# A change to a kernel

A Trainium2 kernel in Tile. Each change is traced through the code before it is run; then its result is given, and at the end why.

## The inputs

From the reference program:

~~~python
kernel_name = 'mk_xattn_ffn_d2_seqx_r8_22d154'
~~~

The reference program's inputs, by name, type and shape:

~~~text
x: float32 [32, 56, 256]
ctx_2048: float32 [32, 1500, 256]
mask_BxS2_bk0: bool [32, 1500]
L0_xattn_decay: float32 []
L0_xattn_W_in: float32 [256, 256]
L0_xattn_b_in: float32 [256]
L0_xattn_W_out: float32 [256, 256]
L0_xattn_b_out: float32 [256]
L0_xattn_gamma: float32 [256]
L0_xattn_beta: float32 [256]
L0_ffn_gate_w: float32 [16, 256]
L0_ffn_w_gate: float32 [16, 176, 256]
L0_ffn_w_up: float32 [16, 176, 256]
L0_ffn_w_down: float32 [16, 256, 176]
L1_ffn_gate_w: float32 [2, 256]
L1_ffn_w_gate: float32 [2, 1024, 256]
L1_ffn_w_up: float32 [2, 1024, 256]
L1_ffn_w_down: float32 [2, 256, 1024]
~~~

## The kernel

This version passes the check below. Lines that stand in the diff are not repeated here, as marked.

~~~python
from contextlib import ExitStack
import concourse.bass as bass
import concourse.tile as tile
from concourse import mybir
from concourse.masks import make_identity
# ... lines 6 to 11 stand in the diff
PSUM = bass.MemoryType.PSUM
DRAM = bass.MemoryType.DRAM
P = 128
B, S, D, T = 32, 56, 256, 1500
KD = D // P
NP = B // 2
GP = 4
NG = NP // GP
TOK = 2 * S
GT = GP * TOK
TA = 11
TM = P * TA
# ... lines 24 to 32 stand in the diff
@with_exitstack
def xattn_ffn_kernel(
    ctx: ExitStack,
    tc: tile.TileContext,
    x: bass.AP,
    cx: bass.AP,
    mask: bass.AP,
    decay: bass.AP,
    w_in: bass.AP,
    b_in: bass.AP,
    w_out: bass.AP,
    b_out: bass.AP,
    gamma: bass.AP,
    beta: bass.AP,
    gw0: bass.AP,
    wg0: bass.AP,
    wu0: bass.AP,
    wd0: bass.AP,
    gw1: bass.AP,
    wg1: bass.AP,
    wu1: bass.AP,
    wd1: bass.AP,
    out: bass.AP,
):
    nc = tc.nc
    V, A, PE, G = nc.vector, nc.scalar, nc.tensor, nc.gpsimd
# ... lines 59 to 83 stand in the diff
            out=c[:, 0:TA, :], in_=cx[b, 0:TM, :].rearrange("(p j) d -> p j d", j=TA)
        )
        nc.sync.dma_start(out=c[0:TR, TA, :], in_=cx[b, TM:T, :])
        return c
    def chunk(j):
        return P if j < TA else TR
    def norm_scales(src, n):
        st = small.tile([P, GP, 6], F32, tag="st", name="st")
        mv = small.tile([P, GP, 2], F32, tag="mv", name="mv")
        rs = small.tile([P, GP], F32, tag="rs", name="rs")
        for q in range(n):
            V.bn_stats(out=st[:, q, :], in_=src[:, q, :])
            V.bn_aggr(out=mv[:, q, :], in_=st[:, q, :])
        A.activation(rs[:, :n], mv[:, :n, 1], AF.Sqrt, bias=eps)
        V.reciprocal(rs[:, :n], rs[:, :n])
        return mv, rs
    def norm(dst, src, n):
        mv, rs = norm_scales(src, n)
        for q in range(n):
            V.tensor_scalar(
# ... lines 104 to 116 stand in the diff
                kd[:, 1:2], kd[:, 0:1], -1.0, kd[:, 0:1], ALU.mult, ALU.min
            )
            A.activation(kd[:, 1:2], kd[:, 1:2], AF.Exp)
            V.tensor_scalar(kd[:, 2:3], kd[:, 1:2], 1.0, None, ALU.add)
            V.reciprocal(kd[:, 2:3], kd[:, 2:3])
            V.tensor_scalar(kd[:, 3:4], kd[:, 0:1], 0.0, kd[:, 1:2], ALU.is_ge, ALU.max)
            V.tensor_tensor(kd[:, 3:4], kd[:, 3:4], kd[:, 2:3], ALU.mult)
            crow = p1.tile([1, T], F32, name="crow")
            V.tensor_tensor_scan(
                crow, kd[:, 3:4].to_broadcast([1, T]), ones[0:1, 0:1].to_broadcast([1, T]), 0.0,
                ALU.mult, ALU.add,
            )
            ccol = p1.tile([P, NCH], F32, name="ccol")
            xv = x.rearrange("(p h) s d -> h s p d", h=2)
            for h in range(2):
                nc.scalar.dma_start(out=xr[64 * h : 64 * h + S, :, :], in_=xv[h])
            nc.scalar.dma_start(out=gw0_sb, in_=gw0)
            nc.scalar.dma_start(out=gw1_sb, in_=gw1)
            win_sb = p1.tile([P, KD, D], F32, name="win_sb")
            wout_sb = p1.tile([P, KD, D], F32, name="wout_sb")
            bin_sb = p1.tile([P, KD], F32, name="bin_sb")
            bout_sb = p1.tile([1, D], F32, name="bout_sb")
            gam = p1.tile([P, D], F32, name="gam")
            bet = p1.tile([P, D], F32, name="bet")
            nc.scalar.dma_start(out=win_sb, in_=w_in)
            nc.scalar.dma_start(out=wout_sb, in_=w_out)
            nc.scalar.dma_start(out=bin_sb, in_=b_in)
            nc.scalar.dma_start(out=bout_sb, in_=b_out)
            nc.scalar.dma_start(out=gam, in_=gamma.partition_broadcast(P))
            nc.scalar.dma_start(out=bet, in_=beta.partition_broadcast(P))
            cz = p1.tile([P, NCH, 2 * B - 1], F32, name="cz")
            G.memset(cz, 0.0)
            cr = ps.tile([P, 512], F32, tag="ps", name="cr")
            crv = crow[:, TR:T].rearrange("o (p j) -> o j p", j=TA)
            for j in range(TA):
                PE.matmul(
                    cr[:, j : j + 1], lhsT=crv[:, j, :], rhs=ones[0:1, 0:1], start=True, stop=True
                )
            PE.matmul(
                cr[0:TR, TA : TA + 1], lhsT=crow[:, 0:TR], rhs=ones[0:1, 0:1],
                start=True, stop=True,
            )
            V.tensor_copy(ccol[:, 0:TA], cr[:, 0:TA])
            V.tensor_copy(ccol[0:TR, TA : TA + 1], cr[0:TR, TA : TA + 1])
            cf = ps.tile([P, 512], F32, tag="ps", name="cf")
            PE.matmul(cf[:, 0:TA], lhsT=flip, rhs=ccol[:, 0:TA], start=True, stop=True)
            for j in range(TA):
                V.tensor_copy(cz[:, j, B - 1 : B], cf[:, TA - 1 - j : TA - j])
            cg = ps.tile([P, 512], F32, tag="ps", name="cg")
            PE.matmul(
                cg[0:TR, 0:1], lhsT=flip[0:TR, P - TR : P], rhs=ccol[0:TR, TA : TA + 1],
                start=True, stop=True,
            )
# ... lines 170 to 181 stand in the diff
                        r = chunk(j)
                        PE.matmul(
                            acc[32 * g : 32 * g + 32, :],
                            lhsT=cz[0:r, j, B - 1 - b : 2 * B - 1 - b],
                            rhs=c[0:r, j, :],
# ... lines 187 to 193 stand in the diff
                for p in range(GP * g, GP * g + GP):
# ... lines 195 to 203 stand in the diff
            PE.matmul(cp[:, 0:1], lhsT=ones, rhs=cs, start=True, stop=True)
            call = p1.tile([P, 1], F32, name="call")
            V.tensor_copy(call, cp[:, 0:1])
            bcol = p1.tile([P, KD], F32, name="bcol")
            V.tensor_scalar(bcol, bin_sb, call, 1.0 / T, ALU.mult, ALU.mult)
            acc_sb = p1.tile([P, D], F32, name="acc_sb")
            V.tensor_copy(acc_sb, acc)
            sp = ps.tile([P, 512], F32, tag="ps", name="sp")
            for k in range(KD):
                PE.matmul(
                    sp[:, k * B : (k + 1) * B], lhsT=acc_sb[:, k * P : (k + 1) * P], rhs=sel4,
                    start=True, stop=True,
                )
            s_sb = p1.tile([P, KD, B], F32, name="s_sb")
            V.tensor_copy(s_sb.rearrange("p k b -> p (k b)"), sp[:, 0 : KD * B])
            hp = ps.tile([P, 512], F32, tag="ps", name="hp")
            h_sb = p1.tile([P, KD, B], F32, name="h_sb")
            for e in range(KD):
                for k in range(KD):
                    PE.matmul(
                        hp[:, e * B : (e + 1) * B],
                        lhsT=win_sb[:, k, e * P : (e + 1) * P], rhs=s_sb[:, k, :],
                        start=(k == 0), stop=(k == KD - 1),
                    )
            for e in range(KD):
                V.tensor_scalar(
                    h_sb[:, e, :], hp[:, e * B : (e + 1) * B], 1.0 / T, bcol[:, e : e + 1],
                    ALU.mult, ALU.add,
                )
            mp = ps.tile([P, 512], F32, tag="ps", name="mp")
            for k in range(KD):
                PE.matmul(
                    mp[0:B, 0:D], lhsT=h_sb[:, k, :], rhs=wout_sb[:, k, :],
                    start=(k == 0), stop=False,
                )
            PE.matmul(mp[0:B, 0:D], lhsT=ones[0:1, 0:B], rhs=bout_sb, start=False, stop=True)
            m_sb = p1.tile([B, D], F32, name="m_sb")
            V.tensor_copy(m_sb, mp[0:B, 0:D])
            for g in range(NG):
# ... lines 243 to 397 stand in the diff
                        )
                    p = GP * g + q
                    A.copy(
# ... lines 401 to 413 stand in the diff
    ) as ctp, tc.tile_pool(name="at2", bufs=2) as at2, tc.tile_pool(
        name="at_tr", bufs=2, space=PSUM
    ) as ptr, tc.tile_pool(name="at_sc", bufs=3, space=PSUM) as psc, tc.tile_pool(
        name="at_pt", bufs=2, space=PSUM
    ) as ppt, tc.tile_pool(name="at_o", bufs=1, space=PSUM) as po:
        def transposed(b):
            c = ctxs[b]
            cT = ctp.tile([P, KD, T], F32, tag="cT", name="cT")
            for k in range(KD):
                for n in range(3):
                    tp = ptr.tile([P, 512], F32, tag="tr", name="tp")
                    for jj in range(4):
                        r = chunk(4 * n + jj)
                        PE.transpose(
                            tp[:, jj * P : jj * P + r],
                            c[0:r, 4 * n + jj, k * P : (k + 1) * P],
                            ident[0:r, 0:r],
                        )
                    dst = cT[:, k, 512 * n : 512 * n + widths[n]]
                    if n == 1:
                        V.tensor_copy(dst, tp[:, 0 : widths[n]])
                    else:
                        A.copy(dst, tp[:, 0 : widths[n]])
            return cT
        def mask_terms(p):
            mu = at.tile([P, T], U8, tag="mu", name="mu")
            for h in range(2):
                nc.sync.dma_start(
                    out=mu[64 * h : 64 * h + 64, :], in_=mask[2 * p + h, :].partition_broadcast(64)
                )
            mf = at2.tile([P, T], F32, tag="mf", name="mf")
            G.tensor_scalar(
                mf[:, 0:TM].rearrange("q (j p) -> q j p", p=P),
                mu[:, 0:TM].rearrange("q (p j) -> q j p", j=TA),
                -1.0, BIG, ALU.add, ALU.mult,
            )
            G.tensor_scalar(mf[:, TM:T], mu[:, TM:T], -1.0, BIG, ALU.add, ALU.mult)
            return mf
        def scores(p, cTs, mf):
            sc = at2.tile([P, T], F32, tag="sc", name="sc")
            mx3 = small.tile([P, 4], F32, tag="mx3", name="mx3")
            for n in range(3):
                w = widths[n]
                cols = slice(512 * n, 512 * n + w)
                sp = psc.tile([P, 512], F32, tag="sp", name="sp")
                for k in range(KD):
                    for h in range(2):
                        PE.matmul(
                            sp[64 * h : 64 * h + 64, 0:w],
                            lhsT=xnp[:, k, p * P + 64 * h : p * P + 64 * h + 64],
                            rhs=cTs[h][:, k, cols],
                            start=(k == 0), stop=(k == KD - 1),
                        )
                V.tensor_tensor_reduce(
                    out=sc[:, cols], in0=sp[:, 0:w], in1=mf[:, cols], scale=1.0,
                    scalar=-3.0e38, op0=ALU.add, op1=ALU.max, accum_out=mx3[:, n : n + 1],
                )
            V.tensor_reduce(mx3[:, 3:4], mx3[:, 0:3], AX.X, ALU.max)
            return sc, mx3
        def attend(p, sc, mx3):
            nb = small.tile([P, 3], F32, tag="nb", name="nb")
            V.tensor_scalar(nb[:, 0:1], mx3[:, 3:4], -ISC, None, ALU.mult)
            A.activation(sc, sc, AF.Exp, bias=nb[:, 0:1], scale=ISC, accum_out=nb[:, 1:2])
            V.reciprocal(nb[:, 1:2], nb[:, 1:2])
            V.tensor_scalar(nb[:, 2:3], mx3[:, 3:4], -0.5 * BIG, None, ALU.is_gt)
            V.tensor_tensor(nb[:, 2:3], nb[:, 2:3], nb[:, 1:2], ALU.mult)
            pT = at.tile([P, NCH, P], F32, tag="pT", name="pT")
            for n in range(3):
                tp = ppt.tile([P, 512], F32, tag="pt", name="tp")
                for jj in range(4):
                    j = 4 * n + jj
                    r = chunk(j)
                    PE.transpose(
                        tp[0:r, jj * P : (jj + 1) * P], sc[:, j * P : j * P + r], ident
                    )
                full = 4 if n < 2 else 3
                V.tensor_copy(
                    pT[:, 4 * n : 4 * n + full, :].rearrange("p j c -> p (j c)"),
                    tp[:, 0 : full * P],
                )
                if full < 4:
                    V.tensor_copy(pT[0:TR, TA, :], tp[0:TR, 3 * P : 4 * P])
            op = po.tile([P, D], F32, tag="op", name="op")
            for j in range(NCH):
                r = chunk(j)
                for h in range(2):
                    PE.matmul(
                        op[64 * h : 64 * h + 64, :],
                        lhsT=pT[0:r, j, 64 * h : 64 * h + 64],
                        rhs=ctxs[2 * p + h][0:r, j, :],
                        start=(j == 0), stop=(j == NCH - 1),
                    )
            V.scalar_tensor_tensor(
                xr[:, p, :], op, nb[:, 2:3], xr[:, p, :], ALU.mult, ALU.add
            )
        mf = mask_terms(0)
        cTs = [transposed(0), transposed(1)]
        for p in range(NP):
            sc, mx3 = scores(p, cTs, mf)
            if p + 1 < NP:
                mf = mask_terms(p + 1)
                cTs = [transposed(2 * p + 2), transposed(2 * p + 3)]
            attend(p, sc, mx3)
            for h in range(2):
                del ctxs[2 * p + h]
# ... lines 519 to 562 stand in the diff
    import numpy as np
    import concourse.bacc as bacc
    from concourse.bass_utils import run_bass_kernel_spmd
    a = {k: np.asarray(v) for k, v in inputs.items()}
    def up(w, n):
        return _halves(w.reshape(n, D).T)
    def down(w, n):
        return w.transpose(0, 2, 1).reshape(n // P, P, D).transpose(1, 0, 2)
    feeds = [
        ("x", a["x"]),
        ("cx", a["ctx_2048"]),
        ("mask", a["mask_BxS2_bk0"]),
        ("decay", a["L0_xattn_decay"].reshape(1, 1)),
        ("w_in", _halves(a["L0_xattn_W_in"].T)),
        ("b_in", a["L0_xattn_b_in"].reshape(KD, P).T),
        ("w_out", _halves(a["L0_xattn_W_out"].T)),
        ("b_out", a["L0_xattn_b_out"].reshape(1, D)),
        ("gamma", a["L0_xattn_gamma"]),
        ("beta", a["L0_xattn_beta"]),
        ("gw0", _halves(a["L0_ffn_gate_w"].T)),
        ("wg0", up(a["L0_ffn_w_gate"], E0 * F0)),
        ("wu0", up(a["L0_ffn_w_up"], E0 * F0)),
        ("wd0", down(a["L0_ffn_w_down"], E0 * F0)),
        ("gw1", _halves(a["L1_ffn_gate_w"].T)),
        ("wg1", up(a["L1_ffn_w_gate"], E1 * F1)),
        ("wu1", up(a["L1_ffn_w_up"], E1 * F1)),
        ("wd1", down(a["L1_ffn_w_down"], E1 * F1)),
    ]
    nc = bacc.Bacc("TRN2", target_bir_lowering=False, num_devices=1)
    arrays, args = {}, []
    for name, v in feeds:
        v = np.ascontiguousarray(v)
        arrays[f"in_{name}"] = v
        args.append(
            nc.dram_tensor(
                f"in_{name}", v.shape, mybir.dt.from_np(v.dtype), kind="ExternalInput"
            ).ap()
        )
    args.append(nc.dram_tensor("out_0", (B, S, D), F32, kind="ExternalOutput").ap())
    with tile.TileContext(nc) as tc:
        xattn_ffn_kernel(tc, *args)
    r = run_bass_kernel_spmd(nc, [arrays], core_ids=[0])
    return r.results[0]["out_0"]
~~~

## The check

Each version is built for the chip and then run in the instruction-level simulator with its race detector on. The run must end, and the outputs must be finite and agree with the reference within bounds. A version can fail by a data race, a semaphore race, a deadlock, NaN or inf, wrong values, a read of memory that it has not written, or a refusal by the build. The simulator fills memory that was never written with NaN and refuses most reads of bytes that still belong to an earlier tile. Tile gives a tile its slot at its first write; tiles of one tag take their slots in the order in which the code first writes them, while other ready work may be reordered; a deadlock over slots is found when the kernel is built.

## Change 1, to the kernel above

~~~diff
--- before.py
+++ after.py
@@ -6,6 +6,7 @@
 from concourse._compat import with_exitstack
 F32 = mybir.dt.float32
 U8 = mybir.dt.uint8
+I32 = mybir.dt.int32
 AF = mybir.ActivationFunctionType
 ALU = mybir.AluOpType
 AX = mybir.AxisListType
@@ -24,9 +25,14 @@
 TR = T - TM
 NCH = TA + 1
 E0, F0, K0 = 16, 176, 6
-NF0 = E0 * F0 // P
-E1, F1 = 2, 1024
-NF1 = E1 * F1 // P
+E1, F1, K1 = 2, 1024, 1
+NQ1 = 4
+H0 = F0 // 2
+H1 = F1 // NQ1 // 2
+W0 = 2 * KD * F0 + 2 * D
+W1 = 2 * KD * (F1 // NQ1) + 2 * D
+NB0 = (B * S * K0 + E0 * (P - 1)) // P
+NB1 = (B * S * K1 + E1 * (P - 1)) // P
 EPS = 1e-5
 BIG = 1e30
 ISC = 1.0 / 16.0
@@ -59,25 +65,34 @@
     const = ctx.enter_context(tc.tile_pool(name="const", bufs=1))
     small = ctx.enter_context(tc.tile_pool(name="small", bufs=3))
     rows = ctx.enter_context(tc.tile_pool(name="rows", bufs=2))
+    allrows = ctx.enter_context(tc.tile_pool(name="allrows", bufs=1))
     cpool = ctx.enter_context(tc.tile_pool(name="ctx", bufs=4))
     dram = ctx.enter_context(tc.tile_pool(name="scratch", bufs=1, space=DRAM))
     ident = const.tile([P, P], F32, name="ident")
     make_identity(nc, ident)
-    flip = const.tile([P, P], F32, name="flip")
-    G.memset(flip, 0.0)
-    G.affine_select(
-        out=flip, in_=flip, compare_op=ALU.not_equal, fill=1.0,
-        base=-(P - 1), pattern=[[1, P]], channel_multiplier=1,
-    )
     ones = const.tile([P, P], F32, name="ones")
     G.memset(ones, 1.0)
+    zero = const.tile([P, D], F32, name="zero")
+    G.memset(zero, 0.0)
     eps = const.tile([P, 1], F32, name="eps")
     G.memset(eps, EPS)
+    before = const.tile([P, P], F32, name="before")
+    G.memset(before, 1.0)
+    G.affine_select(
+        out=before, in_=before, compare_op=ALU.is_gt, fill=0.0,
+        base=0, pattern=[[1, P]], channel_multiplier=-1,
+    )
+    valid = const.tile([P, 1], F32, name="valid")
+    V.tensor_reduce(
+        valid, ident.rearrange("p (h s) -> p h s", s=64)[:, :, 0:S], AX.XY, ALU.add
+    )
+    row = const.tile([P, 1], F32, name="row")
+    V.tensor_reduce(row, before, AX.X, ALU.add)
+    V.tensor_scalar(row, row, -1.0, float(P - 1), ALU.mult, ALU.add)
     xr = const.tile([P, NP, D], F32, name="xr")
     G.memset(xr, 0.0)
     gw0_sb = const.tile([P, KD, E0], F32, name="gw0_sb")
     gw1_sb = const.tile([P, KD, E1], F32, name="gw1_sb")
-    xnp = const.tile([P, KD, NP * P], F32, name="xnp")
     def load_ctx(b):
         c = cpool.tile([P, NCH, D], F32, tag="ctx", name=f"ctx{b}")
         nc.sync.dma_start(
@@ -104,13 +119,217 @@
                 dst[:, q, :], src[:, q, :], mv[:, q, 0:1], rs[:, q : q + 1],
                 ALU.subtract, ALU.mult,
             )
+    def normed_rows(pool, tiles):
+        xn = pool.tile([P, len(tiles), D], F32, tag="all", name="xn")
+        for g in range(0, len(tiles), GP):
+            norm(xn[:, g : g + GP, :], xr[:, tiles[g] : tiles[g] + GP, :], GP)
+        return xn
+    def gate_probs(rt, ptr, pl, xn, n, gw, ne):
+        lp = pl.tile([P, 512], F32, tag="gu", name="lp")
+        for q in range(n):
+            tp = ptr.tile([P, 512], F32, tag="tr", name="tp")
+            for k in range(KD):
+                PE.transpose(tp[:, k * P : (k + 1) * P], xn[:, q, k * P : (k + 1) * P], ident)
+            xT = rows.tile([P, KD * P], F32, tag="xT", name="xT")
+            A.copy(xT, tp[:, 0 : KD * P])
+            for k in range(KD):
+                PE.matmul(
+                    lp[:, q * ne : (q + 1) * ne], lhsT=xT[:, k * P : (k + 1) * P],
+                    rhs=gw[:, k, :], start=(k == 0), stop=(k == KD - 1),
+                )
+        lv = lp[:, 0 : n * ne].rearrange("p (q e) -> p q e", e=ne)
+        mx = rt.tile([P, n], F32, name="mx")
+        V.tensor_reduce(mx, lv, AX.X, ALU.max)
+        pr = rt.tile([P, n, ne + 2], F32, name="pr")
+        V.memset(pr[:, :, ne : ne + 2], -1.0)
+        pv = pr[:, :, 0:ne]
+        V.tensor_tensor(pv, lv, mx.unsqueeze(2).to_broadcast([P, n, ne]), ALU.subtract)
+        A.activation(pv, pv, AF.Exp)
+        V.tensor_reduce(mx, pv, AX.X, ALU.add)
+        V.reciprocal(mx, mx)
+        V.tensor_tensor(pv, pv, mx.unsqueeze(2).to_broadcast([P, n, ne]), ALU.mult)
+        return pr
+    def places(rt, pl, sel, n, ne, kk, nb, wcols):
+        sf = sel.rearrange("p q e -> p (q e)")
+        rk = pl.tile([P, 512], F32, tag="gu", name="rk")
+        PE.matmul(rk[:, 0 : n * ne], lhsT=before, rhs=sf, start=True, stop=True)
+        tot = pl.tile([P, 512], F32, tag="gu", name="tot")
+        PE.matmul(tot[:, 0 : n * ne], lhsT=ones, rhs=sf, start=True, stop=True)
+        cnt = rt.tile([P, ne, n], F32, name="cnt")
+        V.tensor_copy(cnt, tot[:, 0 : n * ne].rearrange("p (q e) -> p e q", e=ne))
+        keep = rt.tile([P, ne, n], F32, name="keep")
+        G.memset(keep, 1.0)
+        G.memset(keep[:, :, 0:1], 0.0)
+        upto = rt.tile([P, ne, n], F32, name="upto")
+        V.tensor_tensor_scan(
+            upto.rearrange("p e q -> p (e q)"), keep.rearrange("p e q -> p (e q)"),
+            cnt.rearrange("p e q -> p (e q)"), 0.0, ALU.mult, ALU.add,
+        )
+        bi = rt.tile([P, ne], I32, name="bi")
+        V.tensor_scalar(bi, upto[:, :, n - 1], float(P - 1), None, ALU.add)
+        V.tensor_scalar(bi, bi, 7, None, ALU.logical_shift_right)
+        nbe = rt.tile([P, ne], F32, name="nbe")
+        V.tensor_copy(nbe, bi)
+        bend = rt.tile([P, ne], F32, name="bend")
+        V.tensor_tensor_scan(bend, ones[:, 0:ne], nbe, 0.0, ALU.mult, ALU.add)
+        first = rt.tile([P, ne], F32, name="first")
+        V.tensor_tensor(first, bend, nbe, ALU.subtract)
+        V.tensor_scalar(first, first, float(P), 1.0, ALU.mult, ALU.add)
+        V.tensor_tensor(upto, upto, cnt, ALU.subtract)
+        V.tensor_tensor(upto, upto, first.unsqueeze(2).to_broadcast([P, ne, n]), ALU.add)
+        pos = rt.tile([P, n, ne], F32, name="pos")
+        V.tensor_tensor(
+            pos, rk[:, 0 : n * ne].rearrange("p (q e) -> p q e", e=ne),
+            upto.rearrange("p e q -> p q e"), ALU.add,
+        )
+        V.tensor_tensor(pos, pos, sel, ALU.mult)
+        if kk > 1:
+            top = rt.tile([P, n, 8], F32, name="top")
+            for q in range(n):
+                V.max(out=top[:, q, :], in_=pos[:, q, :])
+            top = top[:, :, 0:kk]
+        else:
+            top = rt.tile([P, n, 1], F32, name="top")
+            V.tensor_reduce(top, pos, AX.X, ALU.add)
+        pad = rt.tile([P, 1], F32, name="pad")
+        V.tensor_scalar(pad, valid, -float(nb * P + 1), float(nb * P), ALU.mult, ALU.add)
+        to = rt.tile([P, n, kk], I32, name="to")
+        V.tensor_scalar(to, top, pad, None, ALU.add)
+        of = rt.tile([P, n, kk], I32, name="of")
+        V.tensor_scalar(of, top, -1.0, 0.0, ALU.add, ALU.max)
+        past = rt.tile([P, ne], F32, name="past")
+        V.tensor_scalar(past, bend, row, None, ALU.is_le)
+        ex = rt.tile([P, 1], F32, name="ex")
+        V.tensor_reduce(ex, past, AX.X, ALU.add)
+        V.tensor_scalar(ex, ex, float(ne - 1), float(wcols), ALU.min, ALU.mult)
+        ep = pl.tile([P, 512], F32, tag="gu", name="ep")
+        PE.transpose(ep[0:1, 0:P], ex, ident)
+        ei = rt.tile([1, P], I32, name="ei")
+        V.tensor_copy(ei, ep[0:1, 0:P])
+        return to, of, ei
+    def clear_rows(name, nb):
+        xs = dram.tile([nb * P, D], F32, name=f"xs{name}")
+        nc.scalar.dma_start(
+            out=xs.rearrange("(p j) d -> p j d", j=nb),
+            in_=zero.unsqueeze(1).to_broadcast([P, nb, D]),
+        )
+        return xs
+    def scatter_rows(name, xs, xn, to, n, kk, nb):
+        for q in range(n):
+            for k in range(kk):
+                i = G.indirect_dma_start(
+                    out=xs, out_offset=bass.IndirectOffsetOnAxis(ap=to[:, q, k : k + 1], axis=0),
+                    in_=xn[:, q, :], in_offset=None,
+                    bounds_check=nb * P - 1, oob_is_err=False,
+                )
+                tc.declare_no_dep(i.ins, group=f"xs{name}", reason="no two rows have one place")
+                tc.add_to_no_dep_group(f"xs{name}", i.ins)
+    def expert_blocks(name, nb, xs, ei, w, nq, f, wk, ptr, pgu, pht, py):
+        fp = f // nq
+        h = fp // 2
+        doff = 2 * KD * fp
+        piece = doff + 2 * D
+        ys = dram.tile([nb * P, D], F32, name=f"ys{name}")
+        units = [(i, u) for i in range(nb) for u in range(nq)]
+        xT, at, hs, hT, y = {}, {}, {}, {}, {}
+        def rows_in(i):
+            xb = wk.tile([P, D], F32, tag="xb", name="xb")
+            nc.sync.dma_start(out=xb, in_=xs[i * P : (i + 1) * P, :])
+            tp = ptr.tile([P, 512], F32, tag="tr", name="tp")
+            for k in range(KD):
+                PE.transpose(tp[:, k * P : (k + 1) * P], xb[:, k * P : (k + 1) * P], ident)
+            xT[i] = wk.tile([P, KD * P], F32, tag="xbT", name="xbT")
+            A.copy(xT[i], tp[:, 0 : KD * P])
+        def gate_up(i, u):
+            if u == 0:
+                at[i] = PE.value_load(
+                    ei[0:1, i : i + 1], min_val=0, max_val=w.shape[1] - nq * piece
+                )
+            gu = pgu.tile([P, 512], F32, tag="gu", name="gu")
+            for k in range(KD):
+                PE.matmul(
+                    gu[:, 0 : 2 * fp], lhsT=xT[i][:, k * P : (k + 1) * P],
+                    rhs=w[:, bass.ds(at[i] + (u * piece + k * 2 * fp), 2 * fp)],
+                    start=(k == 0), stop=(k == KD - 1),
+                )
+            sg = wk.tile([P, fp], F32, tag="sg", name="sg")
+            A.activation(sg, gu[:, 0:fp], AF.Silu)
+            hs[i, u] = wk.tile([P, fp], F32, tag="hs", name="hs")
+            V.tensor_tensor(hs[i, u], sg, gu[:, fp : 2 * fp], ALU.mult)
+        def turn(i, u):
+            tp = pht.tile([P, 512], F32, tag="ht", name="tp")
+            a = hs.pop((i, u))
+            for c in range(2):
+                PE.transpose(tp[0:h, c * P : (c + 1) * P], a[:, c * h : (c + 1) * h], ident)
+            hT[i, u] = wk.tile([h, 2 * P], F32, tag="hT", name="hT")
+            V.tensor_copy(hT[i, u], tp[0:h, 0 : 2 * P])
+        def down(i, u):
+            if u == 0:
+                y[i] = py.tile([P, 512], F32, tag="y", name="y")
+            a = hT.pop((i, u))
+            for c in range(2):
+                PE.matmul(
+                    y[i][:, 0:D], lhsT=a[:, c * P : (c + 1) * P],
+                    rhs=w[0:h, bass.ds(at[i] + (u * piece + doff + c * D), D)],
+                    start=(u == 0 and c == 0), stop=(u == nq - 1 and c == 1),
+                )
+            if u == nq - 1:
+                yb = wk.tile([P, D], F32, tag="yb", name="yb")
+                A.copy(yb, y.pop(i)[:, 0:D])
+                nc.sync.dma_start(out=ys[i * P : (i + 1) * P, :], in_=yb)
+        with tc.manual_schedule(engines={mybir.EngineType.PE}):
+            rows_in(0)
+            for t in range(len(units) + 2):
+                if t < len(units):
+                    gate_up(*units[t])
+                if 0 <= t - 1 < len(units):
+                    turn(*units[t - 1])
+                if t < len(units) and units[t][1] == 0 and units[t][0] + 1 < nb:
+                    rows_in(units[t][0] + 1)
+                if t >= 2:
+                    down(*units[t - 2])
+        return ys
+    def gather_add(gp, tiles, ys, of, ws, kk):
+        for q, p in enumerate(tiles):
+            for k in range(kk):
+                yg = gp.tile([P, D], F32, tag="yg", name="yg")
+                G.indirect_dma_start(
+                    out=yg, out_offset=None, in_=ys,
+                    in_offset=bass.IndirectOffsetOnAxis(ap=of[:, q, k : k + 1], axis=0),
+                )
+                V.scalar_tensor_tensor(
+                    xr[:, p, :], yg, ws[:, q, k : k + 1], xr[:, p, :], ALU.mult, ALU.add
+                )
     with tc.tile_pool(name="w0", bufs=1) as w0p:
-        wg0_sb = w0p.tile([P, KD, E0 * F0], F32, name="wg0_sb")
-        wu0_sb = w0p.tile([P, KD, E0 * F0], F32, name="wu0_sb")
-        wd0_sb = w0p.tile([P, NF0, D], F32, name="wd0_sb")
+        w0_sb = w0p.tile([P, E0, W0], F32, name="w0_sb")
+        def load_up0(m, w):
+            for k in range(KD):
+                nc.sync.dma_start(
+                    out=w0_sb[:, :, (2 * k + m) * F0 : (2 * k + m + 1) * F0],
+                    in_=w[:, k, :].rearrange("p (e f) -> p e f", f=F0),
+                )
+        def load_down0(w):
+            for e in range(E0):
+                for c in range(2):
+                    r = 0
+                    while r < H0:
+                        f = e * F0 + c * H0 + r
+                        n = min(H0 - r, P - f % P)
+                        o = 2 * KD * F0 + c * D
+                        nc.sync.dma_start(
+                            out=w0_sb[r : r + n, e, o : o + D],
+                            in_=w[f % P : f % P + n, f // P, :],
+                        )
+                        r += n
         with tc.tile_pool(name="p1", bufs=1) as p1, tc.tile_pool(
             name="p1_ps", bufs=2, space=PSUM
         ) as ps, tc.tile_pool(name="p1_acc", bufs=1, space=PSUM) as psa:
+            flip = p1.tile([P, P], F32, name="flip")
+            G.memset(flip, 0.0)
+            G.affine_select(
+                out=flip, in_=flip, compare_op=ALU.not_equal, fill=1.0,
+                base=-(P - 1), pattern=[[1, P]], channel_multiplier=1,
+            )
             kd = p1.tile([1, 4], F32, name="kd")
             nc.sync.dma_start(out=kd[:, 0:1], in_=decay)
             V.scalar_tensor_tensor(
@@ -170,12 +389,14 @@
             V.tensor_copy(cz[0:TR, TA, B - 1 : B], cg[0:TR, 0:1])
             acc = psa.tile([P, D], F32, name="acc")
             ncq = NCH // 4
-            w0_after = {12: (wg0_sb, wg0), 18: (wu0_sb, wu0), 24: (wd0_sb, wd0)}
+            w0_after = {
+                12: lambda: load_up0(0, wg0), 18: lambda: load_up0(1, wu0),
+                24: lambda: load_down0(wd0),
+            }
             for b in range(B):
                 c = load_ctx(b)
                 if b in w0_after:
-                    sb, w = w0_after[b]
-                    nc.sync.dma_start(out=sb, in_=w)
+                    w0_after[b]()
                 for m in range(ncq):
                     for g in range(4):
                         j = 4 * m + g
@@ -187,7 +408,7 @@
                             start=(b == 0 and m == 0),
                             stop=(b == B - 1 and m == ncq - 1),
                         )
-            xn0 = p1.tile([P, NP, D], F32, name="xn0")
+            xn0 = allrows.tile([P, NP, D], F32, tag="all", name="xn0")
             for g in range(NG):
                 gs = slice(GP * g, GP * g + GP)
                 norm(xn0[:, gs, :], xr[:, gs, :], GP)
@@ -195,9 +416,6 @@
                     G.tensor_tensor(xr[:, p, :], xr[:, p, :], bet, ALU.add)
             sel4 = p1.tile([P, B], F32, name="sel4")
             V.tensor_reduce(sel4, ident.rearrange("p (g b) -> p b g", b=B), AX.X, ALU.add)
-            selb = p1.tile([B, B, 64], F32, name="selb")
-            V.tensor_copy(selb, ident[0:B, 0:B].unsqueeze(2).to_broadcast([B, B, 64]))
-            selbf = selb.rearrange("q b s -> q (b s)")
             cs = p1.tile([P, 1], F32, name="cs")
             V.tensor_reduce(cs, cz[:, :, B - 1], AX.X, ALU.add)
             cp = ps.tile([P, 512], F32, tag="ps", name="cp")
@@ -243,155 +461,69 @@
                 gs = slice(GP * g, GP * g + GP)
                 for p in range(GP * g, GP * g + GP):
                     bp = ps.tile([P, 512], F32, tag="ps", name="bp")
-                    PE.matmul(
-                        bp[:, 0:D], lhsT=selbf[:, p * P : (p + 1) * P], rhs=m_sb,
-                        start=True, stop=True,
-                    )
+                    for h in range(2):
+                        PE.matmul(
+                            bp[64 * h : 64 * h + 64, 0:D],
+                            lhsT=ident[0:B, 2 * p + h : 2 * p + h + 1].to_broadcast([B, 64]),
+                            rhs=m_sb, start=True, stop=True,
+                        )
                     V.tensor_tensor(xn0[:, p, :], xn0[:, p, :], bp[:, 0:D], ALU.add)
                 norm(xn0[:, gs, :], xn0[:, gs, :], GP)
                 for p in range(GP * g, GP * g + GP):
                     G.tensor_tensor(xn0[:, p, :], xn0[:, p, :], gam, ALU.mult)
                     V.tensor_tensor(xr[:, p, :], xr[:, p, :], xn0[:, p, :], ALU.add)
         ctxs = {b: load_ctx(b) for b in range(4)}
-        def normed_rows(g):
-            xn = rows.tile([P, GP, D], F32, tag="xn", name="xn")
-            norm(xn, xr[:, GP * g : GP * g + GP, :], GP)
-            return xn
-        def experts(g, pools, nf, ne, xnT, wg, wu, wd, weight):
-            wk, pgu, py = pools
-            ys = [py.tile([P, GT], F32, tag=f"y{k}", name=f"y{k}") for k in range(KD)]
-            hs = {}
-            for i in range(nf + 1):
-                if i < nf:
-                    gp = pgu.tile([P, GT], F32, tag="gp", name="gp")
-                    up = pgu.tile([P, GT], F32, tag="up", name="up")
-                    for w, o in ((wg, gp), (wu, up)):
-                        for k in range(KD):
-                            PE.matmul(
-                                o, lhsT=w[:, k, i * P : (i + 1) * P], rhs=xnT[:, k, :],
-                                start=(k == 0), stop=(k == KD - 1),
-                            )
-                    sg = wk.tile([P, GT], F32, tag="sg", name="sg")
-                    A.activation(sg, gp, AF.Silu)
-                    V.tensor_tensor(sg, sg, up, ALU.mult)
-                    hh = wk.tile([P, GT], F32, tag="hh", name="hh")
-                    V.tensor_tensor(hh, sg, weight(i), ALU.mult)
-                    hs[i] = hh
-                if i > 0:
-                    hh = hs.pop(i - 1)
-                    for k in range(KD):
-                        PE.matmul(
-                            ys[k], lhsT=wd[:, i - 1, k * P : (k + 1) * P], rhs=hh,
-                            start=(i == 1), stop=(i == nf),
-                        )
-            return ys
-        def add_back(g, ys, yT, pm):
-            for k in range(KD):
-                A.copy(
-                    yT[:, k, :].rearrange("p (b s) -> p b s", s=64)[:, :, 0:S],
-                    ys[k].rearrange("p (b s) -> p b s", s=S),
-                )
-            for q in range(GP):
-                tp = pm.tile([P, 512], F32, tag="pm", name="tp")
-                for k in range(KD):
-                    PE.transpose(
-                        tp[:, k * P : (k + 1) * P], yT[:, k, q * P : (q + 1) * P], ident
-                    )
-                p = GP * g + q
-                V.tensor_tensor(xr[:, p, :], xr[:, p, :], tp[:, 0:D], ALU.add)
-        def group_T(wk, pm, xn):
-            xnT = wk.tile([P, KD, GT], F32, tag="xnT", name="xnT")
-            for q in range(GP):
-                tp = pm.tile([P, 512], F32, tag="pm", name="tp")
-                for k in range(KD):
-                    PE.transpose(
-                        tp[:, k * P : (k + 1) * P], xn[:, q, k * P : (k + 1) * P], ident
-                    )
-                for k in range(KD):
-                    V.tensor_copy(
-                        xnT[:, k, q * TOK : (q + 1) * TOK].rearrange("p (h s) -> p h s", s=S),
-                        tp[:, k * P : (k + 1) * P].rearrange("p (h s) -> p h s", s=64)[:, :, 0:S],
-                    )
-            return xnT
-        def gate_probs(pm, xnT, gw, ne):
-            lp = pm.tile([P, 512], F32, tag="pm", name="lp")
-            for q in range(GP):
-                for k in range(KD):
-                    PE.matmul(
-                        lp[0:TOK, q * ne : (q + 1) * ne],
-                        lhsT=xnT[:, k, q * TOK : (q + 1) * TOK], rhs=gw[:, k, :],
-                        start=(k == 0), stop=(k == KD - 1),
-                    )
-            lv = lp[0:TOK, 0 : GP * ne].rearrange("p (q e) -> p q e", e=ne)
-            mx = small.tile([TOK, GP], F32, tag="mx", name="mx")
-            V.tensor_reduce(mx, lv, AX.X, ALU.max)
-            pr = small.tile([TOK, GP, ne + 2], F32, tag=f"pr{ne}", name="pr")
-            V.memset(pr[:, :, ne : ne + 2], -1.0)
-            pv = pr[:, :, 0:ne]
-            V.tensor_tensor(pv, lv, mx.unsqueeze(2).to_broadcast([TOK, GP, ne]), ALU.subtract)
-            A.activation(pv, pv, AF.Exp)
-            V.tensor_reduce(mx, pv, AX.X, ALU.add)
-            V.reciprocal(mx, mx)
-            V.tensor_tensor(pv, pv, mx.unsqueeze(2).to_broadcast([TOK, GP, ne]), ALU.mult)
-            return pr
-        def spread(g, pm, wk, cw, ne):
-            tp = pm.tile([P, 512], F32, tag="pm", name="tp")
-            for q in range(GP):
-                PE.transpose(tp[0:ne, q * TOK : (q + 1) * TOK], cw[:, q, :], ident[0:TOK, 0:TOK])
-            cT = wk.tile([ne, GT], F32, tag="cT", name="cT")
-            V.tensor_copy(cT, tp[0:ne, 0:GT])
-            cd = dram.tile([ne, GT], F32, tag=f"cw{ne}_{g}", name=f"cw{ne}_{g}")
-            nc.sync.dma_start(out=cd, in_=cT)
-            return cd
-        with tc.tile_pool(name="f0", bufs=2) as wk, tc.tile_pool(
-            name="f0y", bufs=1
-        ) as yp, tc.tile_pool(name="f0c", bufs=6) as cwp, tc.tile_pool(
-            name="f0_gu", bufs=2, space=PSUM
-        ) as pgu, tc.tile_pool(name="f0_y", bufs=1, space=PSUM) as py, tc.tile_pool(
-            name="f0_m", bufs=2, space=PSUM
-        ) as pm:
-            yT = yp.tile([P, KD, GP * P], F32, name="yT")
-            G.memset(yT, 0.0)
-            def route0(g):
-                xnT = group_T(wk, pm, normed_rows(g))
-                pr = gate_probs(pm, xnT, gw0_sb, E0)
-                m8 = small.tile([TOK, GP, 8], F32, tag="m8", name="m8")
-                rp = small.tile([TOK, GP, E0 + 2], F32, tag="rp", name="rp")
+        tiles = list(range(NP))
+        with tc.tile_pool(name="f0", bufs=3) as wk, tc.tile_pool(
+            name="f0r", bufs=1
+        ) as rt, tc.tile_pool(name="f0g", bufs=8) as gp, tc.tile_pool(
+            name="f0_tr", bufs=2, space=PSUM
+        ) as ptr, tc.tile_pool(name="f0_gu", bufs=2, space=PSUM) as pgu, tc.tile_pool(
+            name="f0_ht", bufs=2, space=PSUM
+        ) as pht, tc.tile_pool(name="f0_y", bufs=2, space=PSUM) as py:
+            xs = clear_rows("0", NB0)
+            xn = normed_rows(allrows, tiles)
+            pr = gate_probs(rt, ptr, pgu, xn, NP, gw0_sb, E0)
+            m8 = rt.tile([P, NP, 8], F32, name="m8")
+            rp = rt.tile([P, NP, E0 + 2], F32, name="rp")
+            for q in range(NP):
+                V.max(out=m8[:, q, :], in_=pr[:, q, 0:E0])
+            V.memset(m8[:, :, K0:8], -1.0)
+            for q in range(NP):
+                V.match_replace(
+                    out=rp[:, q, :], in_to_replace=m8[:, q, :], in_values=pr[:, q, :],
+                    imm_value=-2.0,
+                )
+            sel = rt.tile([P, NP, E0], F32, name="sel")
+            V.tensor_scalar(sel, rp[:, :, 0:E0], -1.5, valid, ALU.is_lt, ALU.mult)
+            to, of, ei = places(rt, pgu, sel, NP, E0, K0, NB0, W0)
+            scatter_rows("0", xs, xn, to, NP, K0, NB0)
+            cw = rt.tile([P, NP, E0], F32, name="cw")
+            V.tensor_tensor(cw, pr[:, :, 0:E0], sel, ALU.mult)
+            fresh = rt.tile([P, NP, E0], F32, tag="keep", name="fresh")
+            G.memset(fresh, 1.0)
+            G.memset(fresh[:, :, 0:1], 0.0)
+            nth = rt.tile([P, NP, E0], F32, tag="upto", name="nth")
+            V.tensor_tensor_scan(
+                nth.rearrange("p q e -> p (q e)"), fresh.rearrange("p q e -> p (q e)"),
+                sel.rearrange("p q e -> p (q e)"), 0.0, ALU.mult, ALU.add,
+            )
+            ws = rt.tile([P, NP, K0], F32, name="ws")
+            one = rt.tile([P, NP, E0], F32, tag="cnt", name="one")
+            for k in range(K0):
+                V.scalar_tensor_tensor(one, nth, float(K0 - k), cw, ALU.is_equal, ALU.mult)
+                V.tensor_reduce(ws[:, :, k], one, AX.X, ALU.add)
+            ys = expert_blocks(
+                "0", NB0, xs, ei, w0_sb.rearrange("p e w -> p (e w)"), 1, F0,
+                wk, ptr, pgu, pht, py,
+            )
+            gather_add(gp, tiles, ys, of, ws, K0)
+            xnp = allrows.tile([P, KD, NP * P], F32, tag="all", name="xnp")
+            for g in range(NG):
+                xn = rows.tile([P, GP, D], F32, tag="xn", name="xn")
+                norm(xn, xr[:, GP * g : GP * g + GP, :], GP)
                 for q in range(GP):
-                    V.max(out=m8[:, q, :], in_=pr[:, q, 0:E0])
-                V.memset(m8[:, :, K0:8], -1.0)
-                for q in range(GP):
-                    V.match_replace(
-                        out=rp[:, q, :], in_to_replace=m8[:, q, :], in_values=pr[:, q, :],
-                        imm_value=0.0,
-                    )
-                cw = small.tile([TOK, GP, E0], F32, tag="cw0", name="cw")
-                V.tensor_tensor(cw, pr[:, :, 0:E0], rp[:, :, 0:E0], ALU.subtract)
-                return xnT, spread(g, pm, wk, cw, E0)
-            def weight0(cd):
-                def one(i):
-                    t = cwp.tile([P, GT], F32, tag="cwb", name="cwb")
-                    r = 0
-                    while r < P:
-                        e = (i * P + r) // F0
-                        n = min(P, (e + 1) * F0 - i * P) - r
-                        nc.sync.dma_start(
-                            out=t[r : r + n, :], in_=cd[e, :].partition_broadcast(n)
-                        )
-                        r += n
-                    return t
-                return one
-            routed = route0(0)
-            for g in range(NG):
-                ahead = route0(g + 1) if g + 1 < NG else None
-                xnT, cd = routed
-                ys = experts(
-                    g, (wk, pgu, py), NF0, E0, xnT, wg0_sb, wu0_sb, wd0_sb, weight0(cd)
-                )
-                add_back(g, ys, yT, pm)
-                xn = normed_rows(g)
-                for q in range(GP):
-                    tp = pm.tile([P, 512], F32, tag="pm", name="tp")
+                    tp = ptr.tile([P, 512], F32, tag="tr", name="tp")
                     for k in range(KD):
                         PE.transpose(
                             tp[:, k * P : (k + 1) * P], xn[:, q, k * P : (k + 1) * P], ident
@@ -401,13 +533,19 @@
                         xnp[:, :, p * P : (p + 1) * P],
                         tp[:, 0:D].rearrange("p (k c) -> p k c", c=P),
                     )
-                routed = ahead
     w1p = ctx.enter_context(tc.tile_pool(name="w1", bufs=1))
-    wg1_sb = w1p.tile([P, KD, E1 * F1], F32, name="wg1_sb")
-    wu1_sb = w1p.tile([P, KD, E1 * F1], F32, name="wu1_sb")
-    wd1_sb = w1p.tile([P, NF1, D], F32, name="wd1_sb")
-    for sb, w in ((wg1_sb, wg1), (wu1_sb, wu1), (wd1_sb, wd1)):
-        nc.gpsimd.dma_start(out=sb, in_=w)
+    w1_sb = w1p.tile([P, E1 * NQ1, W1], F32, name="w1_sb")
+    fq = F1 // NQ1
+    for m, w in ((0, wg1), (1, wu1)):
+        for k in range(KD):
+            nc.gpsimd.dma_start(
+                out=w1_sb[:, :, (2 * k + m) * fq : (2 * k + m + 1) * fq],
+                in_=w[:, k, :].rearrange("p (e f) -> p e f", f=fq),
+            )
+    nc.gpsimd.dma_start(
+        out=w1_sb[:, :, 2 * KD * fq : W1].rearrange("p e (c d) -> p e c d", d=D),
+        in_=wd1.rearrange("p (e c) d -> p e c d", c=2),
+    )
     widths = [512, 512, T - 1024]
     with tc.tile_pool(name="at", bufs=1) as at, tc.tile_pool(
         name="ctxT", bufs=3
@@ -519,44 +657,38 @@
                 if 2 * p + h + 4 < B:
                     ctxs[2 * p + h + 4] = load_ctx(2 * p + h + 4)
     ov = out.rearrange("(p h) s d -> h s p d", h=2)
-    with tc.tile_pool(name="f1", bufs=2) as wk, tc.tile_pool(
-        name="f1y", bufs=1
-    ) as yp, tc.tile_pool(name="f1c", bufs=2) as cwp, tc.tile_pool(
-        name="f1_gu", bufs=2, space=PSUM
-    ) as pgu, tc.tile_pool(name="f1_y", bufs=1, space=PSUM) as py, tc.tile_pool(
-        name="f1_m", bufs=2, space=PSUM
-    ) as pm:
-        yT = yp.tile([P, KD, GP * P], F32, name="yT1")
-        G.memset(yT, 0.0)
-        def route1(g):
-            xnT = group_T(wk, pm, normed_rows(g))
-            pr = gate_probs(pm, xnT, gw1_sb, E1)
-            cw = small.tile([TOK, GP, E1], F32, tag="cw1", name="cw")
-            V.tensor_tensor(cw[:, :, 0:1], pr[:, :, 0:1], pr[:, :, 1:2], ALU.is_ge)
-            V.tensor_tensor(cw[:, :, 1:2], pr[:, :, 1:2], pr[:, :, 0:1], ALU.is_gt)
-            V.tensor_tensor(cw, cw, pr[:, :, 0:E1], ALU.mult)
-            cd = spread(g, pm, wk, cw, E1)
-            ws = []
-            for e in range(E1):
-                t = cwp.tile([P, GT], F32, tag=f"cwb{e}", name=f"cwb{e}")
-                nc.sync.dma_start(out=t, in_=cd[e, :].partition_broadcast(P))
-                ws.append(t)
-            return xnT, ws
-        routed = route1(0)
+    tiles = list(range(NP))
+    with tc.tile_pool(name="f1", bufs=3) as wk, tc.tile_pool(
+        name="f1r", bufs=1
+    ) as rt, tc.tile_pool(name="f1g", bufs=8) as gp, tc.tile_pool(
+        name="f1_tr", bufs=2, space=PSUM
+    ) as ptr, tc.tile_pool(name="f1_gu", bufs=2, space=PSUM) as pgu, tc.tile_pool(
+        name="f1_ht", bufs=2, space=PSUM
+    ) as pht, tc.tile_pool(name="f1_y", bufs=2, space=PSUM) as py:
+        xs = clear_rows("1", NB1)
+        xn = normed_rows(allrows, tiles)
+        pr = gate_probs(rt, ptr, pgu, xn, NP, gw1_sb, E1)
+        sel = rt.tile([P, NP, E1], F32, name="sel")
+        V.tensor_tensor(sel[:, :, 0:1], pr[:, :, 0:1], pr[:, :, 1:2], ALU.is_ge)
+        V.tensor_tensor(sel[:, :, 1:2], pr[:, :, 1:2], pr[:, :, 0:1], ALU.is_gt)
+        V.tensor_scalar(sel, sel, valid, None, ALU.mult)
+        cw = rt.tile([P, NP, E1], F32, name="cw")
+        V.tensor_tensor(cw, sel, pr[:, :, 0:E1], ALU.mult)
+        ws = rt.tile([P, NP, K1], F32, name="ws")
+        V.tensor_reduce(ws, cw, AX.X, ALU.add)
+        to, of, ei = places(rt, pgu, sel, NP, E1, K1, NB1, NQ1 * W1)
+        scatter_rows("1", xs, xn, to, NP, K1, NB1)
+        ys = expert_blocks(
+            "1", NB1, xs, ei, w1_sb.rearrange("p e w -> p (e w)"), NQ1, F1,
+            wk, ptr, pgu, pht, py,
+        )
+        gather_add(gp, tiles, ys, of, ws, K1)
         for g in range(NG):
-            ahead = route1(g + 1) if g + 1 < NG else None
-            xnT, ws = routed
-            ys = experts(
-                g, (wk, pgu, py), NF1, E1, xnT, wg1_sb, wu1_sb, wd1_sb,
-                lambda i: ws[i // (F1 // P)],
-            )
-            add_back(g, ys, yT, pm)
             for h in range(2):
                 nc.sync.dma_start(
                     out=ov[h][:, GP * g : GP * g + GP, :],
                     in_=xr[64 * h : 64 * h + S, GP * g : GP * g + GP, :],
                 )
-            routed = ahead
 def _halves(w):
     return w.reshape(KD, P, -1).transpose(1, 0, 2)
 def kernel(**inputs):
~~~

### Trace

1. Hunks in order.
 - Constants: adds `I32`, `K1`, `NQ1`, `H0`, `H1`, `W0`, `W1`, `NB0`, `NB1`.
 - `const`: drops `flip` and `xnp`; adds `zero`, `before`, `valid`, `row`, and pool `allrows` (tag `all`, one slot).
 - New or rewritten helpers: `normed_rows`, `gate_probs`, `places`, `clear_rows`, `scatter_rows`, `expert_blocks`, `gather_add`, `load_up0`, `load_down0`.
 - `w0_sb` replaces three weight tiles; `flip` moves to `p1`; `xn0` moves to `allrows`; `selbf` becomes a broadcast column of `ident`.
 - The f0 phase becomes sort, scatter, block experts and gather; `xnp` moves to `allrows`.
 - `w1_sb` replaces three tiles; the f1 phase is rewritten in the same way.

2. Constants. W0 = 2·2·176+512 = 1216 and W1 = 2·2·256+512 = 1536. NB0 = (10752+2032)//128 = 99; NB1 = (1792+254)//128 = 15. A sum of ceil(c/128) over 16 counts totalling 10752 is at most 99, so no block lies past the end. Both are below 128, so one `ei` row holds every block.

3. `before` keeps 1 where i−p > 0, so as lhsT it counts earlier rows. Its row sum is 127−p, and `row` becomes p. `valid` is 1 for p%64 < 56. Each is written before its first read.

4. SBUF in f0, in bytes.
 - const: 512+512+1024+32+512+32+32+16384+128+32 = 19200.
 - small: 224·3 = 672. rows: (1024+4096)·2 = 10240. allrows 16384. ctx 49152. Running sum 95648.
 - w0: 16·1216·4 = 77824, giving 173472.
 - wk: (1024·4+704·2)·3 = 16512. gp 8192, giving 198176.
 - rt: mx 64, pr 1152, m8 512, rp 1152, sel/cnt/keep/upto/pos/cw 6144, five small [P,16] tiles 320, top 512, pad and ex 64, to and of 768, ei 512, ws 384: 11584.
 - Total 209760 against about 208 KiB, leaving about 3,000. The phase fits by the usable size the Trainium skill gives.

5. SBUF in attention: 95648 + w1 49152 + at 1504+6144 + ctxT 36000 + at2 24064 = 212512. Only about 300 bytes remain. The old shared part was const 34496, small 3936, rows 8192 and ctx 49152 = 95776, with the same w1. The new total is 128 bytes smaller than one that built, so it fits.

6. PSUM. f0 and f1 each use tr 2 + gu 2 + ht 2 + y 2 = 8 banks. `lp`, `rk`, `tot`, `ep` share tag `gu` in that order; `lp` is last read when `pv` is formed, before `tot` needs its slot, and `rk` ends at `pos`. In `lp`, each q closes its k=0,1 group before the next `start`, on disjoint columns, so cleared bits do no harm. `bp` has two starts, on partitions 0–63 and 64–127: different quadrants. `y[i]` stays open across units, but has a bank to itself.

7. Does the position arithmetic hold? The scan resets through `keep` at q=0; `upto` minus `cnt` is the count in earlier tiles; `first` is 128·(first block)+1. `pos` is thus 1-based and zero where unselected. For a valid row `pad` = −1, so `to` = pos−1. For an invalid row `to` = nb·P, above `bounds_check` nb·P−1, and skipped; `of` clamps to 0. `bi` holds integers and a shift by 7 after +127 yields the ceiling.

8. Do weights match positions? `V.max` sorts descending, so k=0 is the highest chosen expert. `nth` there is 6 = K0−0; k=5 matches nth 1. `cw` is zero at unselected columns where `nth` repeats. `match_replace` spends the two −1 entries of `m8` on the pad columns. An exact six are marked, unnormalised as before.

9. Weight layout. `load_up0` puts gate k at 2k·176 and up k at (2k+1)·176; `gate_up` reads 352 columns at k·352. `load_down0`, e=0, c=1: f=88, first n=min(88,40)=40 from rows 88–127, then 48 rows from f=128. Last, e=15, c=1 ends at 2815. `down` reads only rows 0:88, so unwritten rows 88–127 of those columns stay unread. For w1, unit e·4+u holds 256 features, and `wd1` split by c=2 puts feature unit·256+c·128+p at row p. Offsets reach 15·1216 = 18240 = `max_val`; in f1 6144 = 12288−6144.

10. Can the PE order block on slots? At t=0: gate_up(0), rows_in(1). t=1: gate_up(1), turn(0), rows_in(2). t=2: gate_up(2), turn(1), rows_in(3), down(0). `hs` holds two or fewer pending, `hT` two, out of three slots. `xT` lives for the current block and the next, of three. For nq=4, rows_in(i+1) comes at u=0, while xT[i] stays in use until u=3: two slots. The last trips run only turn and down. Every release lies earlier in PE order or on another engine fed by it, so no cycle appears.

11. Tag `all` has one slot: `xn0` is last read by the final add to `xr`, then `xn`, last read by the scatters, then `xnp`, last read by `scores`, then f1's `xn`. First writes follow this order. `keep`, `upto`, `cnt` are reused by `fresh`, `nth`, `one` after their last reads in `places`.

12. Are the scatters racing? `clear_rows` writes all of `xs` and is outside the group, so the scatters still follow it. Inside the group the declared absence of order concerns distinct rows: each `pos` is unique and skipped rows write nothing. The Trainium skill's warning on repeated destination indices is not triggered. `rows_in` is not in the group, so its read of `xs` follows every scatter. `ys` is written by all blocks before gathers of the whole tensor.

13. NaN? Padding rows of `xs` are zeros, so unused blocks yield zeros. Pad tokens gather row 0, finite, with weight 0. Pad rows of `xr` begin at zero and get only finite terms.

14. Operand legality: GpSimd touches only SBUF here, while PSUM reads are on Vector and Scalar. `ident[0:B, c:c+1].to_broadcast([B, 64])` is a zero-step stationary operand with K=32 and outputs at 0 and 64, giving m_sb[2p+h]. The Trainium skill does not state a ban on it. PE register loads have at most about three live at once.

15. Weighing: no step reached a failure. The riskiest access is the unordered scatter into `xs`, closed by unique `pos` values and the clear remaining outside the group. The residual doubt is builder handling of the register offsets and the integer shift. The forecast is that the version passes.

Verdict before the run: it passes the check (chance of passing: 74 in 100).

### Result

The version passed the check. It also gave the right result on a Trainium2 chip.

## Why change 1 passed

A near version produced NaN or inf:

~~~text
NonfiniteError: xs0_1310 has 29952 nan elements, 91.40625%
~~~

From that version to this one (the hunks that bear on the fault; 4 others are left out):

~~~diff
--- before.py
+++ after.py
@@ -71,12 +71,8 @@
     ident = const.tile([P, P], F32, name="ident")
     make_identity(nc, ident)
-    flip = const.tile([P, P], F32, name="flip")
-    G.memset(flip, 0.0)
-    G.affine_select(
-        out=flip, in_=flip, compare_op=ALU.not_equal, fill=1.0,
-        base=-(P - 1), pattern=[[1, P]], channel_multiplier=1,
-    )
     ones = const.tile([P, P], F32, name="ones")
     G.memset(ones, 1.0)
+    zero = const.tile([P, D], F32, name="zero")
+    G.memset(zero, 0.0)
     eps = const.tile([P, 1], F32, name="eps")
     G.memset(eps, EPS)
@@ -212,6 +208,12 @@
         V.tensor_copy(ei, ep[0:1, 0:P])
         return to, of, ei
-    def scatter_rows(name, xn, to, n, kk, nb):
+    def clear_rows(name, nb):
         xs = dram.tile([nb * P, D], F32, name=f"xs{name}")
+        nc.scalar.dma_start(
+            out=xs.rearrange("(p j) d -> p j d", j=nb),
+            in_=zero.unsqueeze(1).to_broadcast([P, nb, D]),
+        )
+        return xs
+    def scatter_rows(name, xs, xn, to, n, kk, nb):
         for q in range(n):
             for k in range(kk):
@@ -475,4 +482,5 @@
             name="f0_ht", bufs=2, space=PSUM
         ) as pht, tc.tile_pool(name="f0_y", bufs=2, space=PSUM) as py:
+            xs = clear_rows("0", NB0)
             xn = normed_rows(allrows, tiles)
             pr = gate_probs(rt, ptr, pgu, xn, NP, gw0_sb, E0)
@@ -658,4 +666,5 @@
         name="f1_ht", bufs=2, space=PSUM
     ) as pht, tc.tile_pool(name="f1_y", bufs=2, space=PSUM) as py:
+        xs = clear_rows("1", NB1)
         xn = normed_rows(allrows, tiles)
         pr = gate_probs(rt, ptr, pgu, xn, NP, gw1_sb, E1)
~~~

The easiest place to break was the padding inside expert blocks. `places` rounds each expert's count up to whole blocks of 128 rows, `scatter_rows` writes only the selected tokens' rows, and `rows_in` then loads all 128 rows with `xs[i * P : (i + 1) * P, :]`. The rest of a block has no writer except `clear_rows`, which covers all `nb * P` rows from `zero`.

The near version lacked that fill: its `scatter_rows` allocated `xs` and wrote only scattered rows. Its message fits: 29952 / 0.9140625 = 32768 = 128 × 256, one block. 29952 / 256 = 117 rows were NaN, so 11 were written. The reader is likely the DMA in `rows_in`, on a partly filled expert block; the message names the tensor, not the instruction.

The deciding rule comes from the check's text and the message: never-written memory holds NaN. Order also matters. The clear is a separate DMA outside the no-dependency group `xs0`, so the scatters remain ordered after it, and the members of the group write distinct rows. `xs1` has the same shape of risk and the same fill; a run of phase f1 without it is not run.

The trace in hindsight. Step 13 decided it: "Padding rows of `xs` are zeros", with step 12 placing the clear before the scatters. The recount agrees: 99 and 15 blocks, 209760 bytes in f0, 212512 in attention with about 300 left, 128 below the old total. Step 15 ranked the unordered scatter first; the near run shows that the unwritten padding is a risk at least as close, and step 13 closed it. Step 14 rested partly on the skill's silence about a zero-step stationary operand, and step 10 on how `manual_schedule` orders the PE. The pass settles the builder doubts of step 15, register offsets and the integer shift; the chip's right result is reported separately.

To carry over. When dense rows are replaced by a scatter into padded blocks that are later read whole, check that some write covers the padding rows, and that this write stays ordered before the scatters even when the scatters are declared independent of each other.
